# A change to a kernel

A Trainium2 kernel in raw Bass. Each change is traced through the code before it is run; then its result is given, and at the end why.

## The inputs

From the reference program:

~~~python
kernel_name = 'mk_flamingo_gated_d1_seqx_r8_32e749'
~~~

The reference program's inputs, by name, type and shape:

~~~text
x: float32 [16, 256, 128]
ctx_1024: float32 [16, 64, 128]
mask_1x1xSxS2_ik0: int32 [1, 1, 256, 64]
g_xattn: float32 [1]
g_ffn: float32 [1]
L0_xattn_wq: float32 [128, 128]
L0_xattn_bq: float32 [128]
L0_xattn_wk: float32 [128, 128]
L0_xattn_bk: float32 [128]
L0_xattn_wv: float32 [128, 128]
L0_xattn_bv: float32 [128]
L0_xattn_wo: float32 [128, 128]
L0_xattn_bo: float32 [128]
L0_ffn_router_w: float32 [128, 8]
L0_ffn_router_b: float32 [8]
L0_ffn_w1: float32 [8, 128, 1024]
L0_ffn_b1: float32 [8, 1024]
L0_ffn_w2: float32 [8, 512, 128]
L0_ffn_b2: float32 [8, 128]
~~~

## The kernel

This version passes the check below. Parts that the changes do not touch are left out, as marked.

~~~python
from contextlib import ExitStack
import concourse.bass as bass
from concourse import mybir
ALU = mybir.AluOpType
ACT = mybir.ActivationFunctionType
AX = mybir.AxisListType
F32 = mybir.dt.float32
F32R = mybir.dt.float32r
BF16 = mybir.dt.bfloat16
I32 = mybir.dt.int32
P = 128
MASKED = -(2.0 ** 100)
def need(eng, sem, value):
    if isinstance(value, int) and value <= 0:
        return
    eng.wait_ge(sem, value)
def gated_xattn_moe(nc, x, ctx_in, mask, g_xattn, g_ffn, wq, bq, wk, bk, wv, bv, wo, bo,
                    router_w, router_b, w1, b1, w2, b2, out):
    B, S, D = x.shape
    C = ctx_in.shape[1]
    H = 16
    DK = D // H
    E = router_w.shape[1]
    F2 = w1.shape[2]
    F = F2 // 2
    FB = F // P
    TB = S // P
    T = B * TB
    N = B * S
    G = 4
    HG = H // G
    SLOT = P // G
# ... lines 33 to 37 left out
    CT = T // CH
    FP = B // 2
    ROW = 2 * D + 8
    REGION = N + P
    FT = T + E - 1
    SPARE = FT - T
# ... lines 44 to 58 stand in the diff
    with ExitStack() as stack:
        def sb(name, shape, dt=F32):
            return stack.enter_context(nc.sbuf_tensor("sb_" + name, shape, dt))
        def sem(name):
            return stack.enter_context(nc.semaphore(name))
        ident = sb("ident", [P, P])
        identb = sb("identb", [P, P], BF16)
        before = sb("before", [P, P], BF16)
        ones_b = sb("ones_b", [P, P], BF16)
# ... lines 68 to 77 left out
        region0 = sb("region0", [P, E])
        region_int = sb("region_int", [P, E], I32)
        region_first = sb("region_first", [P, E])
# ... lines 81 to 96 left out
        tanh_g = sb("tanh_g", [P, 2])
        w_1 = sb("w_1", [P, E, F2])
# ... lines 99 to 102 left out
        xr = sb("xr", [P, T, ROW])
        ctx_sb = sb("ctx_sb", [P, B // 2, D])
        early = sb("early", [P, 4096])
        k4 = sb("k4", [P, B, HG, C])
# ... lines 107 to 117 left out
        qT = sb("qT", [P, B, S])
# ... lines 119 to 124 left out
        oT = sb("oT", [P, S])
        hold = sb("hold", [1, 1])
# ... lines 127 to 132 left out
        h2T = sb("h2T", [P, 2, S])
# ... lines 134 to 138 left out
        lbest = sb("lbest", [P, GT])
        onehot = sb("onehot", [P, T, E], BF16)
# ... lines 141 to 176 stand in the diff
        psB = [bank(f"B{g}") for g in range(G)]
        psO = bank("O")
        psY = bank("Y")
        psO16 = psO[:, :].bitcast(BF16)
        shift_parts = shift[:, :, :].rearrange("p t (g x) -> p t g x", g=G)
        tops = top[:, :, :, :].rearrange("p a t (g h) -> p a t g h", g=G)
        psY16 = psY[:, :].bitcast(BF16)
        ctx_sem, mask_sem, wk_sem, wv_sem, wqk_sem, w_in, w_big = (
            sem(n) for n in ("ctx_sem", "mask_sem", "wk_sem", "wv_sem", "wqk_sem", "w_in", "w_big"))
        x_in = [sem(f"x_in{c}") for c in range(CH)]
        const_pool, const_dve = sem("const_pool"), sem("const_dve")
        pads_in = sem("pads_in")
# ... lines 189 to 193 left out
        tanh_done, bv_ready, bo_psum, bo_sum, bo_ready, b1_turned, b1_ready, b2_ready = (
# ... lines 195 to 199 left out
        a_psum, a_max, shift_hi, shift_ready, shift_psum, sm_ready = (
            sem(n) for n in ("a_psum", "a_max", "shift_hi", "shift_ready", "shift_psum", "sm_ready"))
        b_psum, p_ready, pv_done, inv_ready, o_ready = (
            sem(n) for n in ("b_psum", "p_ready", "pv_done", "inv_ready", "o_ready"))
        wo_psum, xb_ready, x2_ready, st2_done, mv2_ready, rstd2_ready, h_ready = (
            sem(n) for n in ("wo_psum", "xb_ready", "x2_ready", "st2_done", "mv2_ready", "rstd2_ready", "h_ready"))
        sigmoid_set = sem("sigmoid_set")
# ... lines 207 to 214 stand in the diff
        fx_psum, fx_ready, w1_ready, g_psum, a_psum2, sig_ready, hid_ready, y_psum, res_ready = (
            sem(n) for n in ("fx_psum", "fx_ready", "w1_ready", "g_psum", "a_psum2", "sig_ready", "hid_ready", "y_psum",
                             "res_ready"))
        W_IN = 8 * 16
# ... lines 219 to 230 stand in the diff
        @block.sync
        def _(sp):
            sp.dma_start(ctx_sb[:, :, :], ctx_in.rearrange("(a b) k d -> (b k) a d", b=2)).then_inc(ctx_sem, 16)
            sp.dma_start(w_k[:, :], wk).then_inc(wk_sem, 16)
# ... lines 235 to 248 left out
            for i in range(W_PARTS):
                n = E // W_PARTS
                sp.dma_start(w_1[:, i * n:(i + 1) * n, :],
                             w1.rearrange("e d f -> d e f")[:, i * n:(i + 1) * n, :]).then_inc(w_big, 16)
                sp.dma_start(w_2[:, i * n:(i + 1) * n, :, :],
                             w2.rearrange("e (k p) d -> p e k d", p=P)[:, i * n:(i + 1) * n, :, :])\
                    .then_inc(w_big, 16)
            sp.wait_ge(const_pool, CONSTANTS)
# ... lines 257 to 275 stand in the diff
            pool.memset(ident[:, :], 0.0).then_inc(const_pool, 1)
            pool.wait_ge(const_pool, 1)
            pool.affine_select(out=ident[:, :], in_=ident[:, :], compare_op=ALU.not_equal, fill=1.0,
                               base=0, pattern=[[-1, P]], channel_multiplier=1).then_inc(const_pool, 1)
            pool.memset(before[:, :], 1.0).then_inc(const_pool, 1)
            pool.memset(pad_rows[:, :], 0.0).then_inc(const_pool, 1)
            pool.wait_ge(const_pool, 4)
            pool.affine_select(out=before[:, :], in_=before[:, :], compare_op=ALU.is_gt, fill=0.0,
                               base=0, pattern=[[1, P]], channel_multiplier=-1).then_inc(const_pool, 1)
            pool.iota(pad_rows[:, 2 * D:2 * D + 1].bitcast(I32), [[0, 1]], base=NO_TOKEN,
                      channel_multiplier=1).then_inc(const_pool, 1)
            pool.memset(ones_b[:, :], 1.0).then_inc(const_pool, 1)
            pool.memset(zero_e[:, :], 0.0).then_inc(const_pool, 1)
# ... lines 289 to 298 stand in the diff
                t0, t1 = c * CT, (c + 1) * CT
                pool.wait_ge(stats_done, 2 * CT * (c + 1))
                need(pool, rstd_ready, 2 * c)
                pool.tensor_scalar(neg1[:, :], mv1[:, t0:t1, 0], -1.0, None, ALU.mult).then_inc(rstd_step, 1)
                pool.tensor_scalar(ve1[:, :], mv1[:, t0:t1, 1], EPS, None, ALU.add).then_inc(rstd_step, 1)
# ... lines 304 to 309 left out
            def add_bias(b):
                pool.wait_ge(bo_ready, 1)
                need(pool, t_psum, b // 2 + 1)
                pool.tensor_tensor(xr[:, b * TB:(b + 1) * TB, 0:D], xr[:, b * TB:(b + 1) * TB, 0:D],
                                   bo_g[:, None, :].to_broadcast([P, TB, D]), ALU.add).then_inc(xb_ready, 1)
            def scatter(t):
                b = t // TB
                pool.wait_ge(pos_ready, routed_by[b] + 1)
                pool.wait_ge(h_ready, t + 1)
# ... lines 319 to 325 stand in the diff
                need(pool, h_ready, TB * (b - 1))
                need(pool, rstd2_ready, 2 * b)
                pool.tensor_scalar(neg2[:, :], mv2[:, par, :, 0], -1.0, None, ALU.mult).then_inc(rstd2_step, 1)
                pool.tensor_scalar(ve2[:, :], mv2[:, par, :, 1], EPS, None, ALU.add).then_inc(rstd2_step, 1)
                pool.wait_ge(rstd2_step, 2 * b + 2)
# ... lines 331 to 358 stand in the diff
                e = pool.value_load(tile_expert[0:1, t:t + 1], min_val=0, max_val=E - 1)
                k = t % NR
                pool.wait_ge(row_in[k], 16 * (t // NR + 1))
                pool.tensor_tensor(fr[:, k, 0:D], fr[:, k, 0:D],
                                   b2_g[:, bass.ds(e, 1), :].rearrange("p o d -> p (o d)"), ALU.add).then_inc(res_ready, 1)
            def store(t):
                u, k = t // NR, t % NR
                pool.wait_ge(fo_ready[k], u + 1)
# ... lines 367 to 380 stand in the diff
        def _(act):
            act.dma_start(mask_i[:, :, :], mask.rearrange("a b (t p) c -> p (a b t) c", p=P)).then_inc(mask_sem, 16)
# ... lines 383 to 438 left out
            def exps(i):
                need(act, pv_done, i)
                for g in range(G):
                    act.wait_ge(b_psum, G * i + g + 1)
                    act.activation(pT[:, g, :, :].rearrange("p a s -> p (a s)"), psB[g][:, :], ACT.Exp, scale=SCALE)\
                        .then_inc(p_ready, 1)
            def norm2(b):
                par = b % 2
                act.wait_ge(rstd2_ready, 2 * b + 2)
                for k in range(TB):
                    t = TB * b + k
                    act.activation(xr[:, t, D:2 * D], xr[:, t, 0:D], ACT.Identity, bias=nmr2[:, par, k:k + 1],
                                   scale=rstd2[:, par, k:k + 1]).then_inc(h_ready, 1)
            def logits_out(b):
                act.wait_ge(lg_psum, b + 1)
                act.activation(lg_raw[:, TB * b:TB * (b + 1), :].rearrange("p t e -> p (t e)"), psB[0][:, 0:TB * E], ACT.Copy)\
                    .then_inc(lg_ready, 1)
# ... lines 456 to 467 stand in the diff
                    logits_out(i - 3)
                if has(i - 2):
                    turn2_out(i - 2)
                if has(i - 2) and logits_at[i - 2] == i:
                    logits_out(i - 2)
                if has(i - 1):
# ... lines 474 to 491 stand in the diff
                act.wait_ge(g_psum, t + 1)
                for f in range(FB):
# ... lines 494 to 506 stand in the diff
            dve.memset(v_one[:, :], 0.0).then_inc(v_zero, 1)
            dve.wait_ge(v_zero, 2)
# ... lines 509 to 597 left out
            dve.tensor_copy(b1T[:, :, :].rearrange("p e k -> p (e k)"), psB[0][:, 0:E * F2 // P])\
                .then_inc(b1_ready, 1)
            dve.wait_ge(bo_sum, 1)
            dve.wait_ge(tanh_done, 1)
            dve.tensor_scalar(bo_g[:, :], bo_g[:, :], tanh_g[:, 0:1], None, ALU.mult).then_inc(bo_ready, 1)
            queries(7)
            dve.wait_ge(const_pool, CONSTANTS)
# ... lines 605 to 613 stand in the diff
                dve.reciprocal(inv[:, :], psO[:, S:2 * S]).then_inc(inv_ready, 1)
                dve.wait_ge(inv_ready, b + 1)
                need(dve, wo_psum, b)
                dve.tensor_tensor(oT[:, :], psO[:, 0:S], inv[:, :], ALU.mult).then_inc(o_ready, 1)
# ... lines 618 to 621 left out
            def add_residual(b):
                dve.wait_ge(wo_psum, b + 1)
                dve.wait_ge(xb_ready, b + 1)
                dve.scalar_tensor_tensor(out=xr[:, TB * b:TB * (b + 1), 0:D],
                                         in0=psY[:, 0:S].rearrange("p (t d) -> p t d", d=D),
                                         scalar=tanh_g[:, 0:1], in1=xr[:, TB * b:TB * (b + 1), 0:D],
                                         op0=ALU.mult, op1=ALU.add).then_inc(x2_ready, 1)
            def statistics2(b):
                dve.wait_ge(x2_ready, b + 1)
                for k in range(TB):
                    dve.bn_stats(st2[:, k, :], xr[:, TB * b + k, 0:D]).then_inc(st2_done, 1)
            def moments2(b):
                dve.wait_ge(st2_done, TB * (b + 1))
                need(dve, rstd2_ready, 2 * (b - 1))
                for k in range(TB):
                    dve.bn_aggr(mv2[:, b % 2, k, :], st2[:, k, :]).then_inc(mv2_ready, 1)
# ... lines 638 to 649 left out
            def choose(n):
                b0, b_end = GROUPS[n]
                t0, t1 = b0 * TB, b_end * TB
                nt = t1 - t0
                r = 7 * n
                dve.wait_ge(lg_ready, b_end)
                dve.tensor_tensor(lg[:, 0:nt, :], lg_raw[:, t0:t1, :], b_r[:, None, :].to_broadcast([P, nt, E]), ALU.add)\
                    .then_inc(route_dve, 1)
                dve.wait_ge(route_dve, r + 1)
                dve.tensor_reduce(lmax[:, 0:nt], lg[:, 0:nt, :], AX.X, ALU.max).then_inc(route_dve, 1)
                dve.wait_ge(route_dve, r + 2)
                dve.tensor_tensor(leq[:, 0:nt, :], lg[:, 0:nt, :], lmax[:, 0:nt, None].to_broadcast([P, nt, E]),
                                  ALU.is_equal).then_inc(route_dve, 1)
                dve.wait_ge(route_dve, r + 3)
                dve.tensor_tensor(lrev[:, 0:nt, :], leq[:, 0:nt, :], rev_expert[:, None, :].to_broadcast([P, nt, E]),
                                  ALU.mult).then_inc(route_dve, 1)
                dve.wait_ge(route_dve, r + 4)
                dve.tensor_reduce(lbest[:, 0:nt], lrev[:, 0:nt, :], AX.X, ALU.max).then_inc(route_dve, 1)
                dve.wait_ge(route_dve, r + 5)
                dve.tensor_tensor(onehot[:, t0:t1, :], lrev[:, 0:nt, :], lbest[:, 0:nt, None].to_broadcast([P, nt, E]),
                                  ALU.is_equal).then_inc(onehot_ready, 1)
            def place(n):
                b0, b_end = GROUPS[n]
                t0, t1 = b0 * TB, b_end * TB
                nt = t1 - t0
# ... lines 675 to 690 stand in the diff
                    maximum(i + 1, 0)
                if has(i - 1):
                    add_residual(i - 1)
                    statistics2(i - 1)
                    moments2(i - 1)
# ... lines 696 to 698 left out
                if has(i + 1):
                    maximum(i + 1, 1)
                if has(i + 1):
                    shift_high(i + 1)
                    shift_low(i + 1)
# ... lines 704 to 734 stand in the diff
                e = dve.value_load(tile_expert[0:1, t:t + 1], min_val=0, max_val=E - 1)
                dve.wait_ge(a_psum2, t + 1)
                need(dve, y_psum, t - 1)
                for f in range(FB):
                    dve.wait_ge(sig_ready, FB * t + f + 1)
                    dve.scalar_tensor_tensor(
                        out=hid[:, k, f * P:(f + 1) * P], in0=up_bank(k)[:, f * P:(f + 1) * P],
                        scalar=b1T[:, bass.ds(e, 1), f:f + 1].rearrange("p o f -> p (o f)"),
                        in1=sig[:, k, f * P:(f + 1) * P], op0=ALU.add, op1=ALU.mult).then_inc(hid_ready, 1)
            def finish(t):
                k = t % NR
                dve.wait_ge(y_psum, t + 1)
                dve.wait_ge(res_ready, t + 1)
# ... lines 748 to 763 stand in the diff
            pe.wait_ge(ctx_sem, 16)
            for c in range(2):
                for k in range(4):
                    last = pe.transpose((psO, psY)[c][:, k * P:(k + 1) * P], ctx_sb[:, 4 * c + k, :], ident[:, :])
                last.then_inc(ctx_psum, 1)
            pe.wait_ge(wk_sem, 32)
            for c in range(2):
                pe.wait_ge((ctx_evac, ctx_evac1)[c], 1)
                last = pe.matmul(psA[:, c * 512:(c + 1) * 512], w_k[:, :], ctxT[:, 8 * c:8 * c + 8, 0, :],
# ... lines 773 to 776 left out
            for t in range(TB):
                last = pe.transpose(psO16[:, t * P:(t + 1) * P], mask_b[:, t, :, :].rearrange("p a k -> p (a k)"),
# ... lines 779 to 816 left out
            def maxima(b, t):
# ... lines 818 to 824 left out
                for hf in range(2):
                    r = slice(C * hf, C * hf + C)
                    last = pe.matmul(psA[:, hf * 512:(hf + 1) * 512], maskT[r, t * P:(t + 1) * P],
                                     identb[r, None, C * hf:C * hf + C].to_broadcast([C, H2, C]), start=False, stop=True,
                                     tile_position=(C * hf, 0))
                last.then_inc(a_psum, 1)
            def scores(b):
                need(pe, p_ready, G * b)
                need(pe, lg_ready, b - 3)
                need(pe, t2_evac, b - 2)
                need(pe, region_ready, sum(at < b for at in place_at))
                if b == 0:
                    pe.wait_ge(bo_sum, 1)
                    pe.wait_ge(b1_ready, 1)
# ... lines 839 to 851 left out
            def subtract_maxima(b):
                pe.wait_ge(sm_ready, b + 1)
                for k in range(2):
                    for g in range(G):
                        r = slice(SLOT * g, SLOT * g + SLOT)
                        last = pe.matmul(psB[g][:, k * S:(k + 1) * S], shift_cols[r, k, :], sm[r, b % 2, :], start=False,
# ... lines 858 to 860 left out
            def values(b, c):
                pe.wait_ge(p_ready, G * (b + 1))
                need(pe, o_ready, b)
                for k in range(2):
                    for g in range(G):
                        c0 = 32 - 32 * k
                        kept = (v_st[:, b, g, c0:c0 + 32], v_one[:, c0:c0 + 32])[c]
                        last = pe.matmul(psO[SLOT * g:SLOT * g + SLOT, c * S:(c + 1) * S], kept, pT[:, g, k, :],
                                         start=(k == 0), stop=(k == 1), tile_position=(0, SLOT * g))
                return last
# ... lines 871 to 884 stand in the diff
                need(pe, p_ready, min(G * (b + 3) + 1, G * B))
                for k in range(TB):
                    last = pe.matmul(psB[0][:, k * E:(k + 1) * E], h2T[:, b % 2, k * P:(k + 1) * P], w_r[:, :],
                                     start=True, stop=True)
                last.then_inc(lg_psum, 1)
            def ranks(n):
                b0, b_end = GROUPS[n]
                t0, t1 = b0 * TB, b_end * TB
                nt = t1 - t0
# ... lines 894 to 904 stand in the diff
            def shifts(b):
                pe.wait_ge(shift_ready, b + 1)
                need(pe, x2_ready, b - 1)
                for t in range(TB):
                    last = pe.transpose(psY16[:, t * P:(t + 1) * P], shift[:, t, :], identb[:, :])
                last.then_inc(shift_psum, 1)
# ... lines 911 to 921 stand in the diff
                    output(i - 1)
                if has(i - 3) and logits_at[i - 3] == i:
                    logits(i - 3)
                if has(i - 2):
                    turn2(i - 2)
# ... lines 927 to 931 left out
                if has(i):
                    values(i, 1)
                    values(i, 0).then_inc(pv_done, 1)
                if has(i - 2) and logits_at[i - 2] == i:
                    logits(i - 2)
                if has(i + 1):
                    scores(i + 1)
                    masks(i + 1)
# ... lines 940 to 957 stand in the diff
                        last = pe.matmul((up_bank, gate_bank)[c](k)[:, f * P:(f + 1) * P], w_1s[:, k, o:o + P], fxT[:, k, :], start=True, stop=True)
                    last.then_inc(done, 1)
# ... lines 960 to 966 stand in the diff
                                     w_2[:, bass.ds(e, 1), f:f + 1, :], start=(f == 0), stop=(f == FB - 1))
                last.then_inc(y_psum, 1)
            turn(0)
# ... lines 970 to 979 stand in the diff
        'L0_ffn_router_b', 'L0_ffn_w1', 'L0_ffn_b1', 'L0_ffn_w2', 'L0_ffn_b2']
# ... lines 981 to 996 left out
~~~

## The check

Each version is built for the chip and then run in the instruction-level simulator with its race detector on. The run must end, and the outputs must be finite and agree with the reference within bounds. A version can fail by a data race, a semaphore race, a deadlock, NaN or inf, wrong values, a read of memory that it has not written, or a refusal by the build. The simulator fills memory that was never written with NaN and refuses most reads of bytes that still belong to an earlier tile. The race detector takes semaphore waits and drains, with what follows from them, as order. Queue order serves between TensorE's matmuls and transposes, except in the row-tile case below; on another engine it does not order a compute instruction's write after an earlier compute instruction's read, whatever the distance. It also counts as data races, when nothing orders them, two engines on one PSUM bank and 32-partition quadrant, reads included; two matmuls from different row tiles of one tiling mode into one bank and quadrant; and two Pool instructions in which different Q7 cores both read or both write the same 16 partitions, the cores being counted from each operand's start partition. A wait on an engine's compute instruction covers its earlier compute instructions. Most reads of SBUF or PSUM bytes last written under another tensor's name are refused, padding included.

## Change 1, to the kernel above

~~~diff
--- before.py
+++ after.py
@@ -44,15 +44,21 @@
     ROWS = E * REGION + SPARE * P
     NO_TOKEN = 2 * N
     GT = 4 * TB
-    GROUPS = [(0, 3), (3, 6), (6, 9), (9, 11), (11, 12), (12, 14), (14, 15), (15, 16)]
+    GROUPS = [(0, 3), (3, 6), (6, 9), (9, 11), (11, 13), (13, 16)]
+    LAST_GROUP = len(GROUPS) - 1
+    EARLY = 3
+    ET = GROUPS[EARLY][1] * TB
+    T1 = (ET * P - E * (P - 1)) // P
+    T2 = FT - T1
     routed_by = {}
     for n, (b0, b1_) in enumerate(GROUPS):
         for b in range(b0, b1_):
             routed_by[b] = n
-    LATE = B - 3
+    LATE = B - 4
     logits_at = {b: b + (3 if b < LATE else 2) for b in range(B)}
     choose_at = [logits_at[b_end - 1] for b0, b_end in GROUPS]
     place_at = [n + 1 for n in choose_at]
+    choose_at[LAST_GROUP] = place_at[LAST_GROUP] = B + 9
     routed = nc.dram_tensor("routed_rows", (ROWS, ROW), F32, kind="Internal").ap()
     pad_block = routed[E * REGION:E * REGION + P, :].rearrange("(a b) r -> a (b r)", a=16)
     out_rows = out.rearrange("b s d -> (b s) d")
@@ -141,36 +147,35 @@
         slot = sb("slot", [P, GT, E])
         slot1 = sb("slot1", [P, GT, E])
         pos = sb("pos", [P, T], I32)
-        count = sb("count", [1, E])
-        ntile = sb("ntile", [1, E])
-        cum = sb("cum", [1, E])
         zero_e = sb("zero_e", [1, E])
-        jump = sb("jump", [1, E])
-        e_sum = sb("e_sum", [1, FT])
-        r_sum = sb("r_sum", [1, FT])
         tile_expert = sb("tile_expert", [1, FT], I32)
         tile_row = sb("tile_row", [1, FT], I32)
         pad_i = sb("pad_i", [1, E], I32)
-        NR = 6
+        NR = T1
         ctxT = early[:, 0:2048].rearrange("p (b r c) -> p b r c", b=B, r=2)
         xh = early[:, 2048:3072].rearrange("p (j t d) -> p j t d", j=2, d=D)
         turned = early[:, 3072:4096].rearrange("p (j s) -> p j s", j=2)
         w_1s = early[:, 0:2 * F2].rearrange("p (k f) -> p k f", k=2)
-        fr = early[:, 2048:2048 + NR * ROW].rearrange("p (k r) -> p k r", k=NR)
+        fxT = early[:, 2048:2048 + 2 * P].rearrange("p (k s) -> p k s", k=2)
+        fo = early[:, 2304:2304 + NR * D].rearrange("p (k d) -> p k d", k=NR)
+        fr = k4[:, :, :, :].rearrange("p b h c -> p (b h c)")[:, 0:NR * ROW].rearrange("p (k r) -> p k r", k=NR)
+        q_flat = qT[:, :, :].rearrange("p b s -> p (b s)")
+        sig = q_flat[:, 0:2 * F].rearrange("p (k f) -> p k f", k=2)
+        hid = q_flat[:, 2 * F:4 * F].rearrange("p (k f) -> p k f", k=2)
+        table = q_flat[0:1, 2048:2816]
+        past = table[:, 0:T2 * E].rearrange("p (t e) -> p t e", e=E)
+        jumps = table[:, 256:256 + T2 * E].rearrange("p (t e) -> p t e", e=E)
+        count, part, full, cum, jump, cum2, jump2, step_e = (
+            table[:, 512 + 8 * k:520 + 8 * k] for k in range(8))
+        taken = table[:, 580:580 + E + 1]
+        r_sum = table[:, 600:600 + T2]
+        e_sum = table[:, 640:640 + T2]
         pT_flat = pT[:, :, :, :].rearrange("p q a s -> p q (a s)")
         pT_all = pT[:, :, :, :].rearrange("p q a s -> p (q a s)")
         kT = pT_all[:, 0:B * C].rearrange("p (b c) -> p b c", c=C)
-        tile_i = pT_all[0:1, 1536:1536 + FT * E].bitcast(I32).rearrange("p (t e) -> p t e", e=E)
-        steps_i = oT[0:1, 0:E * T].bitcast(I32).rearrange("p (e t) -> p e t", t=T)
+        tile_i = pT_all[0:1, 1536:1536 + T2 * E].bitcast(I32).rearrange("p (t e) -> p t e", e=E)
         ctx_flat = ctx_sb[:, :, :].rearrange("p a d -> p (a d)")
-        steps_f = ctx_flat[0:1, 0:E * T].rearrange("p (e t) -> p e t", t=T)
-        tile_f = ctx_flat[0:1, 256:256 + FT * E].rearrange("p (t e) -> p t e", e=E)
-        over = early[0:1, 0:E * T].rearrange("p (e t) -> p e t", t=T)
-        past = early[0:1, 256:256 + FT * E].rearrange("p (t e) -> p t e", e=E)
-        jumps = early[0:1, 768:768 + FT * E].rearrange("p (t e) -> p t e", e=E)
-        fxT = h2T[:, :, 0:P]
-        sig, hid = pT_flat[:, 0:2, :], pT_flat[:, 2:4, :]
-        fo = ctx_sb[:, 0:NR, :]
+        tile_0 = ctx_flat[0:1, 0:T2 * E].rearrange("p (t e) -> p t e", e=E)
         def bank(name, n=1):
             return stack.enter_context(nc.psum_tensor("ps_" + name, [P, n * 512], F32))
         psA = bank("A", 2)
@@ -207,8 +212,9 @@
         t2_psum, t2_evac, lg_psum, lg_ready = (sem(n) for n in ("t2_psum", "t2_evac", "lg_psum", "lg_ready"))
         route_dve, onehot_ready, rank_psum, rank_read, region_ready, pos_ready, scattered = (
             sem(n) for n in ("route_dve", "onehot_ready", "rank_psum", "rank_read", "region_ready", "pos_ready", "scattered"))
-        table_dve, table_ready, pad_ready, padded = (
-            sem(n) for n in ("table_dve", "table_ready", "pad_ready", "padded"))
+        table_dve, table1_ready, table_ready, pad_ready, padded = (
+            sem(n) for n in ("table_dve", "table1_ready", "table_ready", "pad_ready", "padded"))
+        scattered1, w1_act = sem("scattered1"), sem("w1_act")
         row_in = [sem(f"row_in{k}") for k in range(NR)]
         stored = [sem(f"stored{k}") for k in range(NR)]
         fo_ready = [sem(f"fo_ready{k}") for k in range(NR)]
@@ -219,12 +225,16 @@
         W_PARTS = 4
         W_BIG = (2 * W_PARTS + 1) * 16
         IDENT = 2
-        CONSTANTS = 15
+        CONSTANTS = 14
         FIRST, LAST = -2, B + 3
         def up_bank(k):
-            return (psA[:, 0:512], psB[0][:, :])[k]
+            return (psA[:, 0:512], psB[3][:, :])[k]
         def gate_bank(k):
-            return (psA[:, 512:1024], psB[1][:, :])[k]
+            return (psA[:, 512:1024], psB[2][:, :])[k]
+        def turn2_bank(b):
+            return psB[1] if b < B - 2 else psB[0]
+        def rank_bank(n):
+            return psB[2] if n < LAST_GROUP else psB[0]
         def has(b):
             return 0 <= b < B
         block = stack.enter_context(nc.Block())
@@ -257,19 +267,24 @@
             for k in range(SPARE):
                 r0 = E * REGION + k * P
                 sp.dma_start(routed[r0:r0 + P, :], pad_rows[:, :]).then_inc(pads_in, 16)
-            sp.wait_ge(pads_in, 16 * SPARE)
-            sp.wait_ge(pad_ready, 1)
-            for e in range(E // 2):
-                r = sp.value_load(pad_i[0:1, e:e + 1], min_val=0, max_val=ROWS - P)
-                sp.dma_start(routed[bass.ds(r, P), :].rearrange("(a b) r -> a (b r)", a=16), pad_block).then_inc(padded, 16)
-            sp.wait_ge(scattered, 16 * T)
-            sp.wait_ge(padded, 16 * E)
-            sp.wait_ge(table_ready, 2)
             def fetch(u, k):
                 need(sp, stored[k], 16 * u)
                 r = sp.value_load(tile_row[0:1, bass.ds(NR * u + k, 1)], min_val=0, max_val=ROWS - P)
                 sp.dma_start(fr[:, k, :], routed[bass.ds(r, P), :]).then_inc(row_in[k], 16)
-            for t in range(FT):
+            sp.wait_ge(shift_psum, B)
+            sp.wait_ge(scattered1, 16 * ET)
+            sp.wait_ge(table1_ready, 2)
+            for t in range(T1):
+                fetch(0, t)
+            sp.wait_ge(pads_in, 16 * SPARE)
+            sp.wait_ge(pad_ready, 1)
+            for e in range(E):
+                r = sp.value_load(pad_i[0:1, e:e + 1], min_val=0, max_val=ROWS - P)
+                sp.dma_start(routed[bass.ds(r, P), :].rearrange("(a b) r -> a (b r)", a=16), pad_block).then_inc(padded, 16)
+            sp.wait_ge(scattered, 16 * (T - ET))
+            sp.wait_ge(padded, 16 * E)
+            sp.wait_ge(table_ready, 2)
+            for t in range(T1, FT):
                 fetch(t // NR, t % NR)
         @block.gpsimd
         def _(pool):
@@ -289,10 +304,9 @@
             pool.memset(minus_half[:, :], -0.5).then_inc(const_pool, 1)
             pool.iota(rev_int[:, :], [[-1, E]], base=E, channel_multiplier=0).then_inc(const_pool, 1)
             pool.iota(region_int[:, :], [[REGION, E]], base=0, channel_multiplier=0).then_inc(const_pool, 1)
-            pool.iota(steps_i[:, :, :], [[0, E], [P, T]], base=0, channel_multiplier=0).then_inc(const_pool, 1)
-            pool.iota(tile_i[:, :, :], [[1, FT], [0, E]], base=0, channel_multiplier=0).then_inc(const_pool, 1)
+            pool.iota(tile_i[:, :, :], [[P, T2], [0, E]], base=0, channel_multiplier=0).then_inc(const_pool, 1)
             pool.memset(xr[:, :, 2 * D:], 0.0).then_inc(const_pool, 1)
-            pool.wait_ge(const_pool, 14)
+            pool.wait_ge(const_pool, 13)
             pool.iota(xr[:, :, 2 * D:2 * D + 1].bitcast(I32), [[P, T], [0, 1]], base=0,
                       channel_multiplier=1).then_inc(const_pool, 1)
             def rstd(c):
@@ -319,7 +333,8 @@
                 pool.wait_ge(const_pool, CONSTANTS)
                 pool.indirect_dma_start(
                     routed[:, :], bass.IndirectOffsetOnAxis(ap=pos[:, t:t + 1], axis=0),
-                    xr[:, t, :], None, bounds_check=ROWS - 1, oob_is_err=True).then_inc(scattered, 16)
+                    xr[:, t, :], None, bounds_check=ROWS - 1, oob_is_err=True)\
+                    .then_inc(scattered1 if t < ET else scattered, 16)
             def rstd_2(b):
                 par = b % 2
                 pool.wait_ge(mv2_ready, TB * (b + 1))
@@ -331,28 +346,30 @@
                 pool.tensor_tensor(rstd2[:, par, :], ve2[:, :], minus_half[:, 0:TB], ALU.pow).then_inc(rstd2_ready, 1)
                 pool.wait_ge(rstd2_ready, 2 * b + 1)
                 pool.tensor_tensor(nmr2[:, par, :], neg2[:, :], rstd2[:, par, :], ALU.mult).then_inc(rstd2_ready, 1)
-            ready, sent = 0, 0
-            add_bias(0)
-            for i in range(1, LAST):
-                if has(i - 1):
-                    rstd_2(i - 1)
+            ready, sent, biased = 0, 0, 0
+            while biased < 2:
+                add_bias(biased)
+                biased += 1
+            for i in range(1, B):
+                rstd_2(i - 1)
                 for n, (b0, b_end) in enumerate(GROUPS):
-                    if place_at[n] == i:
+                    if place_at[n] == i and n <= EARLY:
                         ready = b_end * TB
-                room = 3 if i < B else T
+                room = 3
                 while sent < ready and room:
                     scatter(sent)
                     sent += 1
                     room -= 1
-                if has(i):
-                    add_bias(i)
-                if i == 2:
+                while biased < min(3 * i + 3, B):
+                    add_bias(biased)
+                    biased += 1
+                if i == 6:
                     pool.wait_ge(w_big, W_BIG)
                     pool.wait_ge(tanh_done, 1)
                     pool.tensor_scalar(b2_g[:, :, :].rearrange("p e d -> p (e d)"),
                                        b2_g[:, :, :].rearrange("p e d -> p (e d)"), tanh_g[:, 1:2], None, ALU.mult)\
                         .then_inc(b2_ready, 1)
-            while sent < T:
+            while sent < ready:
                 scatter(sent)
                 sent += 1
             def residual(t):
@@ -367,14 +384,30 @@
                 pool.indirect_dma_start(
                     out_rows, bass.IndirectOffsetOnAxis(ap=fr[:, k, 2 * D:2 * D + 1].bitcast(I32), axis=0),
                     fo[:, k, :], None, bounds_check=N - 1, oob_is_err=False).then_inc(stored[k], 16)
-            pool.wait_ge(table_ready, 2)
+            pool.wait_ge(table1_ready, 2)
             pool.wait_ge(b2_ready, 1)
             residual(0)
             residual(1)
+            scatter(ET)
+            scatter(ET + 1)
+            rstd_2(B - 1)
             for t in range(FT):
+                if t + 2 == T1:
+                    pool.wait_ge(table_ready, 2)
                 if t + 2 < FT:
                     residual(t + 2)
-                store(t)
+                if t == 0:
+                    scatter(ET + 2)
+                    scatter(ET + 3)
+                elif 6 <= t < 9:
+                    scatter(ET + 4 + 2 * (t - 6))
+                    scatter(ET + 5 + 2 * (t - 6))
+                elif 9 <= t < 12:
+                    store(2 * t - 13)
+                    store(2 * t - 12)
+                else:
+                    store(t - 1)
+            store(FT - 1)
             for k in range(NR):
                 pool.wait_ge(stored[k], 16 * ((FT + NR - 1 - k) // NR))
         @block.scalar
@@ -456,12 +489,12 @@
             def turn2_out(b):
                 act.wait_ge(t2_psum, b + 1)
                 need(act, lg_psum, b - 1)
-                act.activation(h2T[:, b % 2, :], psB[1][:, 0:S], ACT.Copy).then_inc(t2_evac, 1)
+                act.activation(h2T[:, b % 2, :], turn2_bank(b)[:, 0:S], ACT.Copy).then_inc(t2_evac, 1)
             def shifts(b):
                 act.wait_ge(shift_psum, b + 1)
                 need(act, b_psum, G * (b - 1))
                 act.activation(sm[:, b % 2, :], psY16[:, 0:S], ACT.Copy).then_inc(sm_ready, 1)
-            for i in range(FIRST, LAST):
+            for i in range(FIRST, B - 1):
                 if has(i):
                     exps(i)
                 if has(i - 3) and logits_at[i - 3] == i:
@@ -474,18 +507,17 @@
                     norm2(i - 1)
                 if has(i + 1):
                     shifts(i + 1)
-                if i == B - 1:
-                    act.activation(hold[:, :], tanh_g[0:1, 0:1], ACT.Sigmoid).then_inc(sigmoid_set, 1)
-            act.wait_ge(pads_in, 16 * SPARE)
-            act.wait_ge(pad_ready, 1)
-            for e in range(E // 2, E):
-                r = act.value_load(pad_i[0:1, e:e + 1], min_val=0, max_val=ROWS - P)
-                act.dma_start(routed[bass.ds(r, P), :].rearrange("(a b) r -> a (b r)", a=16), pad_block).then_inc(padded, 16)
+            def weights(t):
+                k = t % 2
+                e = act.value_load(tile_expert[0:1, t:t + 1], min_val=0, max_val=E - 1)
+                need(act, a_psum2, t - 1)
+                act.activation(w_1s[:, k, 0:F], w_1[:, bass.ds(e, 1), 0:F].rearrange("p o f -> p (o f)"), ACT.Copy)\
+                    .then_inc(w1_act, 1)
             def rows(t):
                 k = t % 2
                 act.wait_ge(fx_psum, t + 1)
                 need(act, a_psum2, t - 1)
-                act.activation(fxT[:, k, :], psB[2 + k][:, 0:P], ACT.Copy).then_inc(fx_ready, 1)
+                act.activation(fxT[:, k, :], psB[1][:, 0:P], ACT.Copy).then_inc(fx_ready, 1)
             def gates_of(t):
                 k = t % 2
                 e = act.value_load(tile_expert[0:1, t:t + 1], min_val=0, max_val=E - 1)
@@ -494,13 +526,38 @@
                     act.activation(sig[:, k, f * P:(f + 1) * P], gate_bank(k)[:, f * P:(f + 1) * P], ACT.Sigmoid,
                                    bias=b1T[:, bass.ds(e, 1), FB + f:FB + f + 1].rearrange("p o f -> p (o f)"))\
                         .then_inc(sig_ready, 1)
-            act.wait_ge(table_ready, 2)
+            exps(B - 1)
+            turn2_out(B - 3)
+            act.wait_ge(w_big, W_BIG)
+            act.wait_ge(table1_ready, 2)
+            weights(0)
+            logits_out(B - 3)
+            act.activation(hold[:, :], tanh_g[0:1, 0:1], ACT.Sigmoid).then_inc(sigmoid_set, 1)
             rows(0)
+            weights(1)
             rows(1)
+            norm2(B - 2)
+            act.wait_ge(b1_ready, 1)
+            gates_of(0)
             for t in range(FT):
-                gates_of(t)
+                if t + 2 < T1:
+                    weights(t + 2)
+                if t == 1:
+                    norm2(B - 1)
+                if t + 1 == T1:
+                    act.wait_ge(table_ready, 2)
+                if t + 1 < FT:
+                    gates_of(t + 1)
                 if t + 2 < FT:
                     rows(t + 2)
+                if t == 0:
+                    turn2_out(B - 2)
+                if t == 1:
+                    logits_out(B - 2)
+                if t == 2:
+                    turn2_out(B - 1)
+                if t == 3:
+                    logits_out(B - 1)
         @block.vector
         def _(dve):
             dve.memset(v_st[:, :, :, :], 0.0).then_inc(v_zero, 1)
@@ -605,9 +662,8 @@
             dve.tensor_copy(rev_expert[:, :], rev_int[:, :]).then_inc(const_dve, 1)
             dve.tensor_copy(region0[:, :], region_int[:, :]).then_inc(const_dve, 1)
             dve.tensor_copy(region_first[:, :], region_int[:, :]).then_inc(const_dve, 1)
-            dve.tensor_copy(steps_f[:, :, :], steps_i[:, :, :]).then_inc(const_dve, 1)
-            dve.tensor_copy(tile_f[:, :, :], tile_i[:, :, :]).then_inc(const_dve, 1)
-            dve.wait_ge(const_dve, 13)
+            dve.tensor_copy(tile_0[:, :, :], tile_i[:, :, :]).then_inc(const_dve, 1)
+            dve.wait_ge(const_dve, 12)
             def invert(b):
                 dve.wait_ge(pv_done, b + 1)
                 need(dve, o_ready, b)
@@ -675,16 +731,16 @@
                 r = 7 * n
                 dve.wait_ge(rank_psum, n + 1)
                 need(dve, region_ready, n)
-                dve.tensor_tensor(slot[:, 0:nt, :], psB[2][:, 0:nt * E].rearrange("p (t e) -> p t e", e=E),
+                dve.tensor_tensor(slot[:, 0:nt, :], rank_bank(n)[:, 0:nt * E].rearrange("p (t e) -> p t e", e=E),
                                   region0[:, None, :].to_broadcast([P, nt, E]), ALU.add).then_inc(route_dve, 1)
                 dve.wait_ge(route_dve, r + 6)
-                dve.tensor_tensor(region0[:, :], psB[2][:, nt * E:(nt + 1) * E], region0[:, :], ALU.add)\
+                dve.tensor_tensor(region0[:, :], rank_bank(n)[:, nt * E:(nt + 1) * E], region0[:, :], ALU.add)\
                     .then_inc(region_ready, 1)
                 dve.tensor_tensor(slot1[:, 0:nt, :], slot[:, 0:nt, :], onehot[:, t0:t1, :], ALU.mult).then_inc(route_dve, 1)
                 dve.wait_ge(route_dve, r + 7)
                 with nc.allow_low_precision(reason="row numbers: integers below 2**24"):
                     dve.tensor_reduce(pos[:, t0:t1], slot1[:, 0:nt, :], AX.X, ALU.add).then_inc(pos_ready, 1)
-            for i in range(FIRST, LAST + 2):
+            for i in range(FIRST, B - 1):
                 if has(i - 1):
                     invert(i - 1)
                 if has(i + 1):
@@ -704,31 +760,54 @@
                 for n, (b0, b_end) in enumerate(GROUPS):
                     if choose_at[n] == i:
                         choose(n)
-            dve.wait_ge(region_ready, len(GROUPS))
             chain = [0]
             def link(ins):
                 chain[0] += 1
                 ins.then_inc(table_dve, 1)
                 dve.wait_ge(table_dve, chain[0])
-            dve.tensor_copy(pad_i[:, :], region0[0:1, :]).then_inc(pad_ready, 1)
-            link(dve.tensor_tensor(count[:, :], region0[0:1, :], region_first[0:1, :], ALU.subtract))
-            link(dve.tensor_tensor(over[:, :, :], count[:, :, None].to_broadcast([1, E, T]), steps_f[:, :, :], ALU.is_gt))
-            link(dve.tensor_reduce(ntile[:, :], over[:, :, :], AX.X, ALU.add))
-            link(dve.tensor_tensor_scan(cum[:, :], ntile[:, :], zero_e[:, :], 0.0, ALU.add, ALU.add))
-            link(dve.tensor_scalar(jump[:, :], ntile[:, :], -float(P), float(REGION), ALU.mult, ALU.add))
-            link(dve.tensor_tensor(past[:, :, :], tile_f[:, :, :], cum[:, None, :].to_broadcast([1, FT, E]), ALU.is_ge))
-            link(dve.tensor_tensor(jumps[:, :, :], past[:, :, :], jump[:, None, :].to_broadcast([1, FT, E]), ALU.mult))
-            link(dve.tensor_reduce(e_sum[:, :], past[:, :, :], AX.X, ALU.add))
-            link(dve.tensor_reduce(r_sum[:, :], jumps[:, :, :], AX.X, ALU.add))
-            dve.tensor_scalar(tile_expert[:, :], e_sum[:, :], float(E - 1), None, ALU.min).then_inc(table_ready, 1)
-            dve.scalar_tensor_tensor(out=tile_row[:, :], in0=tile_f[:, :, 0], scalar=float(P), in1=r_sum[:, :],
-                                     op0=ALU.mult, op1=ALU.add).then_inc(table_ready, 1)
-            dve.wait_ge(table_ready, 2)
+            def first_table():
+                link(dve.tensor_tensor(count, region0[0:1, :], region_first[0:1, :], ALU.subtract))
+                link(dve.tensor_scalar(part, count, float(P), None, ALU.max))
+                link(dve.tensor_tensor(full, count, part, ALU.subtract))
+                link(dve.tensor_tensor_scan(cum, full, zero_e[:, :], 0.0, ALU.add, ALU.add))
+                link(dve.tensor_scalar(jump, full, -1.0, float(REGION), ALU.mult, ALU.add))
+                link(dve.tensor_tensor(past[:, 0:T1, :], tile_0[:, 0:T1, :], cum[:, None, :].to_broadcast([1, T1, E]), ALU.is_ge))
+                link(dve.tensor_tensor(jumps[:, 0:T1, :], past[:, 0:T1, :], jump[:, None, :].to_broadcast([1, T1, E]), ALU.mult))
+                with nc.allow_low_precision(reason="expert numbers: integers below 8"):
+                    dve.tensor_reduce(tile_expert[:, 0:T1], past[:, 0:T1, :], AX.X, ALU.add).then_inc(table1_ready, 1)
+                link(dve.tensor_reduce(r_sum[:, 0:T1], jumps[:, 0:T1, :], AX.X, ALU.add))
+                dve.tensor_tensor(tile_row[:, 0:T1], tile_0[:, 0:T1, 0], r_sum[:, 0:T1], ALU.add).then_inc(table1_ready, 1)
+            def tiles_taken():
+                link(dve.tensor_tensor(part, full, cum, ALU.subtract))
+                link(dve.tensor_scalar(part, part, float(T1 * P), 0.0, ALU.add, ALU.max))
+                dve.memset(taken[:, E:E + 1], 0.0).then_inc(table_dve, 1)
+                chain[0] += 1
+                link(dve.tensor_tensor(taken[:, 0:E], part, full, ALU.min))
+                link(dve.tensor_tensor(step_e, taken[:, 1:E + 1], taken[:, 0:E], ALU.subtract))
+                link(dve.tensor_scalar(step_e, step_e, float(REGION), None, ALU.add))
+            def tiles_left():
+                link(dve.scalar_tensor_tensor(out=count, in0=region0[0:1, :], scalar=float(P - 1), in1=region_first[0:1, :],
+                                              op0=ALU.add, op1=ALU.subtract))
+                link(dve.tensor_scalar(part, count, float(P), None, ALU.max))
+                link(dve.tensor_tensor(full, count, part, ALU.subtract))
+                link(dve.tensor_tensor(full, full, taken[:, 0:E], ALU.subtract))
+                link(dve.tensor_tensor_scan(cum2, full, zero_e[:, :], 0.0, ALU.add, ALU.add))
+                link(dve.tensor_tensor(jump2, step_e, full, ALU.subtract))
+            def second_table():
+                link(dve.tensor_tensor(past[:, :, :], tile_0[:, :, :], cum2[:, None, :].to_broadcast([1, T2, E]), ALU.is_ge))
+                link(dve.tensor_tensor(jumps[:, :, :], past[:, :, :], jump2[:, None, :].to_broadcast([1, T2, E]), ALU.mult))
+                link(dve.tensor_reduce(e_sum, past[:, :, :], AX.X, ALU.add))
+            def second_rows():
+                link(dve.tensor_reduce(r_sum, jumps[:, :, :], AX.X, ALU.add))
+                dve.tensor_scalar(tile_expert[:, T1:FT], e_sum, float(E - 1), None, ALU.min).then_inc(table_ready, 1)
+                dve.scalar_tensor_tensor(out=tile_row[:, T1:FT], in0=r_sum, scalar=taken[:, 0:1], in1=tile_0[:, :, 0],
+                                         op0=ALU.add, op1=ALU.add).then_inc(table_ready, 1)
             def weights(t):
                 k = t % 2
+                f0 = F if t < T1 else 0
                 e = dve.value_load(tile_expert[0:1, t:t + 1], min_val=0, max_val=E - 1)
                 need(dve, a_psum2, t - 1)
-                dve.tensor_copy(w_1s[:, k, :], w_1[:, bass.ds(e, 1), :].rearrange("p o f -> p (o f)"))\
+                dve.tensor_copy(w_1s[:, k, f0:], w_1[:, bass.ds(e, 1), f0:].rearrange("p o f -> p (o f)"))\
                     .then_inc(w1_ready, 1)
             def gate(t):
                 k = t % 2
@@ -748,16 +827,43 @@
                 need(dve, stored[k], 16 * (t // NR))
                 dve.scalar_tensor_tensor(out=fo[:, k, :], in0=(psO, psY)[t % 2][:, 0:D], scalar=tanh_g[:, 1:2],
                                          in1=fr[:, k, 0:D], op0=ALU.mult, op1=ALU.add).then_inc(fo_ready[k], 1)
+            invert(B - 2)
+            first_table()
+            dve.wait_ge(table1_ready, 2)
             dve.wait_ge(w_big, W_BIG)
             weights(0)
             weights(1)
+            add_residual(B - 2)
+            statistics2(B - 2)
+            moments2(B - 2)
+            place(LAST_GROUP - 1)
+            invert(B - 1)
             gate(0)
             for t in range(FT):
+                if t == 0:
+                    add_residual(B - 1)
+                    statistics2(B - 1)
+                    moments2(B - 1)
                 if t + 2 < FT:
                     weights(t + 2)
                 if t + 1 < FT:
                     gate(t + 1)
                 finish(t)
+                if t == 2:
+                    tiles_taken()
+                if t == 4:
+                    choose(LAST_GROUP)
+                if t == 5:
+                    place(LAST_GROUP)
+                    dve.wait_ge(region_ready, LAST_GROUP + 1)
+                    dve.tensor_copy(pad_i[:, :], region0[0:1, :]).then_inc(pad_ready, 1)
+                if t == 6:
+                    tiles_left()
+                if t == 7:
+                    second_table()
+                if t == 8:
+                    second_rows()
+                    dve.wait_ge(table_ready, 2)
         @block.tensor
         def _(pe):
             pe.wait_ge(const_pool, IDENT)
@@ -871,14 +977,18 @@
             def output(b):
                 pe.wait_ge(o_ready, b + 1)
                 need(pe, sm_ready, min(b + 2, B))
+                if b == B - 1:
+                    pe.wait_ge(x2_ready, b)
                 for t in range(TB):
                     last = pe.matmul(psY[:, t * D:(t + 1) * D], oT[:, t * P:(t + 1) * P], w_o[:, :], start=True, stop=True)
                 last.then_inc(wo_psum, 1)
             def turn2(b):
                 pe.wait_ge(h_ready, TB * (b + 1))
                 need(pe, p_ready, min(G * (b + 2) + 2, G * B))
+                if b >= B - 2:
+                    pe.wait_ge(lg_ready, b)
                 for k in range(TB):
-                    last = pe.transpose(psB[1][:, k * P:(k + 1) * P], xr[:, TB * b + k, D:2 * D], ident[:, :])
+                    last = pe.transpose(turn2_bank(b)[:, k * P:(k + 1) * P], xr[:, TB * b + k, D:2 * D], ident[:, :])
                 last.then_inc(t2_psum, 1)
             def logits(b):
                 pe.wait_ge(t2_evac, b + 1)
@@ -894,11 +1004,13 @@
                 pe.wait_ge(onehot_ready, n + 1)
                 need(pe, region_ready, n)
                 need(pe, p_ready, min(G * place_at[n] + 3, G * B))
-                pe.matmul(psB[2][:, 0:nt * E], before[:, :], onehot[:, t0:t1, :], start=True, stop=False,
+                if n == LAST_GROUP:
+                    pe.wait_ge(lg_ready, B)
+                pe.matmul(rank_bank(n)[:, 0:nt * E], before[:, :], onehot[:, t0:t1, :], start=True, stop=False,
                           skip_group_check=True)
                 for k in range(nt):
                     w = nt - k
-                    last = pe.matmul(psB[2][:, (k + 1) * E:(nt + 1) * E], ones_b[:, :],
+                    last = pe.matmul(rank_bank(n)[:, (k + 1) * E:(nt + 1) * E], ones_b[:, :],
                                      onehot[:, t0 + k:t0 + k + 1, :].to_broadcast([P, w, E]), start=False, stop=(k == nt - 1),
                                      skip_group_check=True)
                 last.then_inc(rank_psum, 1)
@@ -911,11 +1023,11 @@
             pe.wait_ge(mask_evac, 1)
             pe.wait_ge(k4_ready, HG)
             pe.wait_ge(k8_ready, H2)
-            pe.wait_ge(const_dve, 13)
+            pe.wait_ge(const_dve, 12)
             pe.wait_ge(const_pool, CONSTANTS)
             pe.wait_ge(q_ready, FP)
             pe.wait_ge(t_evac, FP)
-            for i in range(FIRST, LAST + 2):
+            for i in range(FIRST, B):
                 if has(i):
                     subtract_maxima(i)
                 if has(i - 1):
@@ -940,18 +1052,25 @@
                     shifts(i + 1)
                 if has(i + 2):
                     maxima(i + 2, 0)
-            pe.wait_ge(table_ready, 2)
+            pe.wait_ge(table1_ready, 2)
             pe.wait_ge(w_big, W_BIG)
             def turn(t):
-                j, k = t % NR, t % 2
+                j = t % NR
                 pe.wait_ge(row_in[j], 16 * (t // NR + 1))
-                need(pe, fx_ready, t - 1)
-                pe.transpose(psB[2 + k][:, 0:P], fr[:, j, D:2 * D], ident[:, :]).then_inc(fx_psum, 1)
+                need(pe, fx_ready, t)
+                if t == 0:
+                    pe.wait_ge(t2_evac, B - 2)
+                pe.transpose(psB[1][:, 0:P], fr[:, j, D:2 * D], ident[:, :]).then_inc(fx_psum, 1)
             def up(t):
                 k = t % 2
                 pe.wait_ge(fx_ready, t + 1)
                 pe.wait_ge(w1_ready, t + 1)
+                pe.wait_ge(w1_act, min(t + 1, T1))
                 need(pe, hid_ready, FB * (t - 1))
+                if t == 0:
+                    pe.wait_ge(a_max, TB * B)
+                if t == 1:
+                    pe.wait_ge(region_ready, LAST_GROUP)
                 for c, done in ((1, g_psum), (0, a_psum2)):
                     for f in range(FB):
                         o = c * F + f * P
@@ -960,7 +1079,12 @@
             def down(t):
                 k = t % 2
                 e = pe.value_load(tile_expert[0:1, t:t + 1], min_val=0, max_val=E - 1)
-                need(pe, fo_ready[(t - 2) % NR], (t - 2) // NR + 1)
+                if t == 0:
+                    pe.wait_ge(o_ready, B)
+                if t == 1:
+                    pe.wait_ge(x2_ready, B)
+                if t >= 2:
+                    pe.wait_ge(fo_ready[(t - 2) % NR], (t - 2) // NR + 1)
                 for f in range(FB):
                     pe.wait_ge(hid_ready, FB * t + f + 1)
                     last = pe.matmul((psO, psY)[k][:, 0:D], hid[:, k, f * P:(f + 1) * P],
@@ -970,10 +1094,24 @@
             turn(1)
             up(0)
             for t in range(FT):
+                if t == 0:
+                    output(B - 1)
                 if t + 1 < FT:
                     up(t + 1)
                 if t + 2 < FT:
                     turn(t + 2)
+                if t == 0:
+                    turn2(B - 2)
+                if t == 1:
+                    logits(B - 2)
+                if t == 2:
+                    turn2(B - 1)
+                if t == 3:
+                    logits(B - 1)
+                if t == 5:
+                    ranks(LAST_GROUP)
+                if t == T1:
+                    pe.wait_ge(table_ready, 2)
                 down(t)
 _INS = ['x', 'ctx_1024', 'mask_1x1xSxS2_ik0', 'g_xattn', 'g_ffn', 'L0_xattn_wq', 'L0_xattn_bq', 'L0_xattn_wk',
         'L0_xattn_bk', 'L0_xattn_wv', 'L0_xattn_bv', 'L0_xattn_wo', 'L0_xattn_bo', 'L0_ffn_router_w',
~~~

### Trace

1. Hunks in order.
 - Constants: GROUPS goes to six groups; EARLY, ET, T1, T2 are new; LATE goes from B-3 to B-4; the last group's `choose_at`/`place_at` become B+9.
 - Buffers: NR = T1. fr moves into k4, sig/hid/tables into qT, fxT/fo into early; the steps buffers go.
 - Semaphores: table1_ready, scattered1, w1_act, and NR-sized row_in, stored, fo_ready.
 - Banks: up_bank(1) is psB[3], gate_bank(1) is psB[2], plus `turn2_bank` and `rank_bank`. CONSTANTS is 14.
 - SP: early fetches, then all pad copies. Pool: one fewer iota, scatters split, biases earlier, the tail interleaved.
 - ACT: loop ends at B-2, half the weight copies are added, the tail is interleaved. DVE: loop ends at B-2, two tables.
 - PE: loop ends at B-1; turn2, logits, ranks and output get tail calls and some new waits.

2. Numbers. GROUPS ends at 16, so B = 16, with G = 4. The table columns are 8 wide, so E = 8. The two-half banks of 512 give S = 256, TB = 2, T = 32, and FT = 39. ET = 11*2 = 22. T1 = (2816 - 1016)//128 = 14. T2 = 25. D = 128 and ROW = 264.

3. Do the new views fit? fr needs 14*264 = 3696 columns; k4 has 16*4*C, 4096 with C = 64. fo ends at 2304 + 1792 = 4096, exactly the end of early. fxT ends at 2304. sig and hid fill q_flat 0:2048. In the table view of 768 columns, past takes 0:200, jumps 256:456, the eight rows 512:576, taken 580:589, r_sum 600:625 and e_sum 640:665. Nothing overlaps.

4. Constant counts. The Pool increments are ident 2, before and pad_rows 4, affine 5, iota 6, ones_b 7, zero_e 8, minus_half 9, rev_int 10, region_int 11, tile_i 12, xr memset 13, final iota 14. `pool.wait_ge(const_pool, 13)` and CONSTANTS = 14 agree. On DVE one copy is removed, and both waits on `const_dve`, DVE's and PE's, go from 13 to 12.

5. Is k4 still read when fr is loaded? SP waits `shift_psum, B`, so for shifts(15), which PE issues at i = 14 after scores(15) and masks(15). Matmuls complete in program order by the Trainium skill's TensorE page, so those key reads are over. The table's bytes in qT are batches 8 to 10, and `invert(B - 2)` has waited `pv_done` 15 before the table is written. Both closed.

6. Schedules with LATE = 12. `logits_at[b]` is b+3 for b up to 11, and b+2 from 12. So logits_at[11] = 14, logits_at[12] = 14, logits_at[13] = 15. choose_at = 5, 8, 11, 13, 14, 25 and place_at = 6, 9, 12, 14, 15, 25. Before the change, logits_at[12] was 15. Batch 12 is therefore the one whose logits move one trip earlier.

7. First loop trips on PE: i = -2 reaches only maxima(0,0) of the printed calls and i = -1 reaches scores(0). A middle trip, i = 8: subtract_maxima(8), output(7), logits(5), turn2(6), values(8), scores(9). logits(5) waits `p_ready` at min(4*8 + 1, 64) = 33, the first exponential of batch 8. ACT's exps(8) needs only subtract_maxima(8), issued earlier in this trip. Closed for every b+3 call.

8. Trip i = 14 on PE, in printed order: subtract_maxima(14), output(13), logits(11), turn2(12), values(14,1), values(14,0), then `if has(i - 2) and logits_at[i - 2] == i: logits(i - 2)`, which is logits(12), and only afterwards scores(15), masks(15), shifts(15).
 logits(11) waits for min(4*14+1, 64) = 57, given by exps(14). turn2(12) waits for min(4*14+2, 64) = 58, also from exps(14). values(14) waits for 60. All are reachable.

9. Can logits(12) pass? Its unchanged line is `need(pe, p_ready, min(G * (b + 3) + 1, G * B))`, here min(4*15 + 1, 64) = 61. exps(0) to exps(14) supply 4*15 = 60. The 61st increment is the first activation of exps(15), after `act.wait_ge(b_psum, G * i + g + 1)`, also 61. That signal must follow batch 15's scores and mask/maximum terms. scores(15) stands behind logits(12) on the same PE queue and subtract_maxima(15) stands in trip 15. PE waits for ACT, and ACT waits for PE work that is queued behind this wait.

10. Could something else lift p_ready to 61? values(b) waits `G * (b + 1)` as the whole of batch b's exponentials, and scores(b) takes `G * b` as the earlier batches. An extra increment in left-out lines would spoil those counts. The exact increment of b_psum lies in left-out lines 858 to 860 or nearby, but no placement there gives batch 15's signal before its own scores.
 In the version before, a b+2 call first came at b = 13: the cap made its wait 64, and values(15) had already waited for 64. Batch 12 is the first b+2 call not hidden by the cap: 61 against 60.

11. The other engines at that point. ACT reaches logits_out(12), waits `lg_psum` 13, and never gets it; so exps(15), placed after the loop, is not even reached. That is a second closure of the same cycle. DVE's choose(4) waits `lg_ready` 13. SP waits for `shift_psum` 16 and stands at 15. Nobody moves.

12. Remaining places, briefly. scores(15) waits `need(pe, lg_ready, b - 3)`, only 12, while logits(12) would have put its result in psB[0] just before. Lifting of lg_ready to 13 is not asked, so that bank would be exposed to an unordered overwrite once the hang were gone. It lies behind the hang.
 Biases run ahead up to 3i+3, each behind `t_psum`, so they come after the transposes; this closes. Pool's early scatter counts reach 22: 21 at i = 14 and 22 at i = 15. The integer reduce into tile_expert is under `allow_low_precision`; its operands are SBUF on DVE, legal.
 For turn(0), `t2_evac` B-2 orders the reuse of psB[1] after turn2_out(13).

13. Weighing. The wait of 61 at PE trip 14 does not depend on data or timing, and is met before any of the new tail runs. The missing lg_ready order for psB[0] is only reachable past it. The forecast is a deadlock, with PE at logits(12) and ACT at logits_out(12).

Verdict before the run: it deadlocks (chance of passing: 3 in 100).

### Result

The version deadlocked.

~~~text
DeadlockException: Deadlock detected!
simulate(): machine quiescent with 22 timeline(s) still parked — deadlock:
  core 0 I-1129: parked on SemWait { wait: SyncWait { sync_type: semaphore, id: 163, ant_name: Some("mv2_ready"), wait_mode: sem_ge_imm, wait_value: Some(30), wait_reg: None }, receive_overhead_ns: 8 }
  core 0 I-2435: parked on SemWait { wait: SyncWait { sync_type: semaphore, id: 169, ant_name: Some("lg_psum"), wait_mode: sem_ge_imm, wait_value: Some(13), wait_reg: None }, receive_overhead_ns: 8 }
  core 0 I-5007: parked on SemWait { wait: SyncWait { sync_type: semaphore, id: 170, ant_name: Some("lg_ready"), wait_mode: sem_ge_imm, wait_value: Some(13), wait_reg: None }, receive_overhead_ns: 7 }
[cut]
~~~

## Trying a fix

Step 9 found it: `lg_psum` 13 is `logits_out(12)`, `lg_ready` 13 `choose(4)`, `mv2_ready` 30 `rstd_2(14)`; the message is cut. `LATE = B - 4` set it off. Waits must follow `logits_at`, keeping step 12's bank safe. Separately, `ALU.max` breaks both tables' rounding to multiples of 128.

~~~diff
--- before.py
+++ after.py
@@ -768,6 +768,6 @@
             def first_table():
                 link(dve.tensor_tensor(count, region0[0:1, :], region_first[0:1, :], ALU.subtract))
-                link(dve.tensor_scalar(part, count, float(P), None, ALU.max))
-                link(dve.tensor_tensor(full, count, part, ALU.subtract))
+                link(dve.tensor_scalar(part, count, -63.5, 1.5 * 2.0 ** 30, ALU.add, ALU.add))
+                link(dve.tensor_scalar(full, part, -1.5 * 2.0 ** 30, None, ALU.add))
                 link(dve.tensor_tensor_scan(cum, full, zero_e[:, :], 0.0, ALU.add, ALU.add))
                 link(dve.tensor_scalar(jump, full, -1.0, float(REGION), ALU.mult, ALU.add))
@@ -789,6 +789,6 @@
                 link(dve.scalar_tensor_tensor(out=count, in0=region0[0:1, :], scalar=float(P - 1), in1=region_first[0:1, :],
                                               op0=ALU.add, op1=ALU.subtract))
-                link(dve.tensor_scalar(part, count, float(P), None, ALU.max))
-                link(dve.tensor_tensor(full, count, part, ALU.subtract))
+                link(dve.tensor_scalar(part, count, -63.5, 1.5 * 2.0 ** 30, ALU.add, ALU.add))
+                link(dve.tensor_scalar(full, part, -1.5 * 2.0 ** 30, None, ALU.add))
                 link(dve.tensor_tensor(full, full, taken[:, 0:E], ALU.subtract))
                 link(dve.tensor_tensor_scan(cum2, full, zero_e[:, :], 0.0, ALU.add, ALU.add))
@@ -937,5 +937,5 @@
             def scores(b):
                 need(pe, p_ready, G * b)
-                need(pe, lg_ready, b - 3)
+                need(pe, lg_ready, sum(at < b for at in logits_at.values()))
                 need(pe, t2_evac, b - 2)
                 need(pe, region_ready, sum(at < b for at in place_at))
@@ -993,5 +993,5 @@
             def logits(b):
                 pe.wait_ge(t2_evac, b + 1)
-                need(pe, p_ready, min(G * (b + 3) + 1, G * B))
+                need(pe, p_ready, min(G * logits_at[b] + 1, G * B))
                 for k in range(TB):
                     last = pe.matmul(psB[0][:, k * E:(k + 1) * E], h2T[:, b % 2, k * P:(k + 1) * P], w_r[:, :],
~~~

`logits(12)` now waits for 57 of 60, and `scores(15)` for `lg_ready` 13, which `logits_out(12)` gives without batch 15. With `ALU.max`, `full` is never positive, so experts overshoot. Near 1.5 * 2^30 fp32 steps are 128, so subtracting 63.5 first makes the addition round counts down to whole tiles. The risk is the long tail, never run so far: a race there, or an ordering that rests on left-out lines, could still show. Chance of passing: 66 in 100.

The patched version passed the check.

The pass confirms that trip 14 no longer hangs and that the tail is ordered and gives right values; the patched version was not run on a chip. The patch cures the deadlock and keeps the shorter distance for `logits(12)`. It gives up only the freedom of `scores(15)` to start before `logits_out(12)` ends. No run tested the `lg_ready` hunk or the rounding hunks alone; for those the argument rests on the code.

## Why change 1 failed

The deciding rule comes from the code: an in-order queue must not wait for a count that only later work on that queue enables. Before the change `LATE = B - 3` put `logits(12)` in trip 15, after `subtract_maxima(15)`, so `exps(15)` could supply the 61st increment.

The old tile count compared `count` with the multiples of 128 in `steps_f`; the new tables need `full` as `count` rounded down to a multiple of 128, which `ALU.max` does not give.

A chip would hang too on the wait; the Trainium skill's page on debugging hangs lists unsatisfiable semaphore waits as a cause.

The trace in hindsight. The forecast was right. Steps 8 to 11 decided it. Step 9's reading of `b_psum` leaned on left-out lines, as step 10 says, and the deadlock fits that reading. Step 7 leaves out that `exps(8)` also waits for `pv_done` 8, which `values(7, 0)` gives a trip earlier; its conclusion holds. The second fault in step 12, `scores(15)` with `lg_ready` only 12, is real by the printed lines, was never run alone, and is absent from the patched version, which waits for 13. Step 12 left the new table arithmetic unexamined: `part` is max(`count`, 128), so `full` in `first_table` is never positive and cannot be the count of rows in full tiles. By the code that gives wrong tables behind the hang; no run showed it.

To carry over. When a schedule constant moves a call to an earlier trip, recompute every wait that encodes the old distance, both in that call, such as `b + 3`, and in the calls that wait for its results, such as `b - 3` in `scores`, and check where a cap like `G * B` used to hide the mismatch. Once a hang is found, still check the arithmetic of the new code behind it.
